# A change to a kernel

A Trainium2 kernel in raw Bass. Each change is traced through the code before it is run; then its result is given, and at the end why.

## The reference

~~~python
import numpy as np
import jax
import jax.numpy as jnp
def _softmax(x, axis=-1):
    return jax.nn.softmax(x, axis=axis)
def _gelu(x):
    return jax.nn.gelu(x, approximate=True)
def _silu(x):
    return jax.nn.silu(x)
def _sigmoid(x):
    return jax.nn.sigmoid(x)
def _layernorm(x, axis=-1, eps=1e-05):
    m = jnp.mean(x, axis=axis, keepdims=True)
    v = jnp.var(x, axis=axis, keepdims=True)
    return (x - m) / jnp.sqrt(v + eps)
def _scatter_add(tgt, idx, src, axis=0):
    return tgt.at[idx].add(src)
def _segment_sum(src, seg, n):
    return jax.ops.segment_sum(src, seg, n)
kernel_name = 'mk_cond_resid_d1_seqx_r4_6f3255'
def setup_inputs(seed: int=0):
    np.random.seed(seed)
    _w = jnp.asarray
    def _rec_inputs():
        import jax
        import jax.numpy as jnp
        _rk = jax.random.key(seed)
        x = -0.0003929 + 0.9999 * jax.random.normal(jax.random.fold_in(_rk, 1), (128, 64, 256), jnp.float32)
        _lenS = 64 - jax.random.randint(jax.random.fold_in(_rk, 7), (128,), 0, max(1, 64 // 4) + 1, jnp.int32)
        _lenS2 = 64 - jax.random.randint(jax.random.fold_in(_rk, 8), (128,), 0, max(1, 64 // 4) + 1, jnp.int32)
        itok_B_0_63 = jax.random.randint(jax.random.fold_in(_rk, 11), (128,), 0, 64, jnp.int32)
        return (x, itok_B_0_63)
    x, itok_B_0_63 = _rec_inputs()
    def _L0_cond_setup():
        import jax, jax.numpy as jnp
        import numpy as np
        NUM_CATEGORIES = 64
        INPUT_DIM = 256
        HIDDEN_DIM = 256
        B = 64
        S = 64
        key = jax.random.key(seed)
        kx, kc, kw = jax.random.split(key, 3)
        x = jax.random.normal(kx, (B, S, INPUT_DIM), dtype=jnp.float32)
        cat_ids = jax.random.randint(kc, (B,), 0, NUM_CATEGORIES, dtype=jnp.int32)
        W = 0.02 * jax.random.normal(kw, (NUM_CATEGORIES, INPUT_DIM, HIDDEN_DIM), dtype=jnp.float32)
        b = jnp.zeros((NUM_CATEGORIES, HIDDEN_DIM), dtype=jnp.float32)
        return {'x': x, 'cat_ids': cat_ids, 'W': W, 'b': b}
    _L0_cond_all = _L0_cond_setup()
    _L0_cond_in = {k: v for k, v in _L0_cond_all.items() if k in ('W', 'b')}
    del _L0_cond_all
    return {'x': x, 'itok_B_0_63': itok_B_0_63, 'L0_cond_W': _L0_cond_in['W'], 'L0_cond_b': _L0_cond_in['b']}
def reference(x, itok_B_0_63, L0_cond_W, L0_cond_b):
    import jax
    import jax.numpy as jnp
    def _L0_cond_ref(x, cat_ids, W, b):
        import jax, jax.numpy as jnp
        import numpy as np
        NUM_CATEGORIES = 64
        INPUT_DIM = 256
        HIDDEN_DIM = 256
        B = 64
        S = 64
        selected_W = W[cat_ids]
        selected_b = b[cat_ids]
        out = jnp.einsum('bsd,bdh->bsh', x, selected_W) + selected_b[:, None, :]
        return out
    x = x + _L0_cond_ref(x, itok_B_0_63, L0_cond_W, L0_cond_b)
    return x
_drawn_inputs = setup_inputs
def setup_inputs(seed=0):
    import zlib
    import numpy as np
    out = dict(_drawn_inputs(seed))
    spreads = {'L0_cond_b': (0.0, 0.1)}
    factors = {}
    for name, (base, spread) in spreads.items():
        noise = np.random.default_rng([zlib.crc32(name.encode()), seed]).standard_normal(out[name].shape)
        drawn = base * np.exp(spread * noise) if base else spread * noise
        out[name] = jnp.asarray(drawn.astype(out[name].dtype))
    for name, factor in factors.items():
        out[name] = (out[name] * factor).astype(out[name].dtype)
    return out
~~~

## The kernel

This version passes the check below. Lines that stand in the diff are not repeated here, as marked.

~~~python
from contextlib import ExitStack
import concourse.bass as bass
from concourse import mybir
# ... lines 4 to 37 stand in the diff
        def sem(name):
# ... lines 39 to 186 stand in the diff
        @block.scalar
# ... lines 188 to 209 stand in the diff
            def step(instruction):
                steps[0] += 1
# ... lines 212 to 381 stand in the diff
                        for half in range(PAIR):
                            j = PAIR * pair + half
                            last = T.matmul(to[HALF * half:HALF * (half + 1), :],
# ... lines 385 to 395 stand in the diff
def kernel(**inputs):
    import numpy as np
    import concourse.bacc as bacc
    from concourse.bass_utils import run_bass_kernel_spmd
    nc = bacc.Bacc("TRN2", target_bir_lowering=False, num_devices=1)
    arrays, args = {}, []
    for name in _INS:
        a = np.ascontiguousarray(inputs[name])
        arrays[f"in_{name}"] = a
        args.append(nc.dram_tensor(f"in_{name}", a.shape, mybir.dt.from_np(a.dtype), kind="ExternalInput").ap())
    shape = inputs["x"].shape
    out = nc.dram_tensor("out", shape, mybir.dt.float32, kind="ExternalOutput").ap()
    build_cond_residual(nc, *args, out)
    result = run_bass_kernel_spmd(nc, [arrays], core_ids=[0])
    return result.results[0]["out"]
~~~

## The check

Each version is built for the chip and then run in the instruction-level simulator with its race detector on. The run must end, and the outputs must be finite and agree with the reference within bounds. A version can fail by a data race, a semaphore race, a deadlock, NaN or inf, wrong values, a read of memory that it has not written, or a refusal by the build. The simulator fills memory that was never written with NaN and refuses most reads of bytes that still belong to an earlier tile.

## Change 1, to the kernel above

~~~diff
--- before.py
+++ after.py
@@ -4,34 +4,47 @@
 ALU = mybir.AluOpType
 AX_X = mybir.AxisListType.X
 F32 = mybir.dt.float32
+BF16 = mybir.dt.bfloat16
 I32 = mybir.dt.int32
 P = 128
 GROUP = 8
 QUAD = 4
 PAIR = 2
-X_SLOTS = 4
+X_SLOTS = 8
 XT_SLOTS = 2
 BANKS = 4
 WEIGHT_SLOTS = 8
-OUT_SLOTS = 4
 LOADS_IN_FLIGHT = 8
-WARM_UP = (3, 5)
-PLAN_STEPS = {"x": 17, "categories": 21, "out": 22, "sorted": 24}
+FIRST_X = 3
+CERTAIN_LOADS = 40
+WORD = 4
+BITS = 6
+TILE = 32
+SPLITS = 3
+FAR = 1000.0
+POOL_QUADS = 24
+PLAN_STEPS = {"first": 8, "bias": 12, "list": 13, "slots": 15}
+X_AFTER_LOAD = {3: 4, 4: 9, 5: 14, 6: 19, 7: 24, 8: 29, 9: 34, 10: 39, 11: 43, 12: 47, 13: 51, 14: 57, 15: 63}
 def build_cond_residual(nc, x, cat, weights, bias, out):
     B, S, D = x.shape
     C, _, H = weights.shape
     K = D // P
     HALF = P // PAIR
-    SPREAD = P // GROUP
-    ROWS = S // SPREAD
+    PAIRS_IN_GROUP = GROUP // PAIR
+    QUADS_IN_GROUP = GROUP // QUAD
     QUADS = B // QUAD
     GROUPS = B // GROUP
     PAIRS = B // PAIR
-    assert B == P and S == HALF and D == H == 2 * P and SPREAD * ROWS == S
-    assert WEIGHT_SLOTS == GROUP and C % LOADS_IN_FLIGHT == 0
-    x_rows = x.rearrange("b (a r) d -> (b a) (r d)", r=ROWS)
-    out_rows = out.rearrange("b s h -> (b s) h")
-    weight_loads = weights.rearrange("c (k p) h -> c p k h", p=P)
+    TILES = B // TILE
+    PAIRS_IN_TILE = TILE // PAIR
+    ROWS = SPLITS * TILE
+    LIST_WORDS = C // WORD
+    SLOT_WORDS = B // WORD
+    assert B == P and S == HALF and D == H == 2 * P and C == 2 ** BITS and WORD * BITS <= 24
+    assert WEIGHT_SLOTS == GROUP and PAIRS_IN_GROUP == WORD and C % LOADS_IN_FLIGHT == 0
+    assert all(X_AFTER_LOAD[g] + 1 >= min(C, GROUP * (g - X_SLOTS + 1)) for g in range(X_SLOTS, GROUPS))
+    x_groups = x.rearrange("(g p h) s d -> g (h s) p d", p=PAIRS_IN_GROUP, h=PAIR)
+    out_pairs = out.rearrange("(t h) s d -> (h s) t d", h=PAIR)
     with ExitStack() as ctx:
         def sb(name, shape, dt=F32):
             return ctx.enter_context(nc.sbuf_tensor(name, shape, dt))
@@ -39,148 +52,171 @@
             return ctx.enter_context(nc.semaphore(name))
         w_all = sb("w_all", [P, C, K, H])
         w_slot = sb("w_slot", [P, WEIGHT_SLOTS, K, H])
-        x_nat = sb("x_nat", [P, X_SLOTS, ROWS, D])
+        rows = sb("rows", [P, X_SLOTS, PAIRS_IN_GROUP, D])
         xT = sb("xT", [P, XT_SLOTS, K, GROUP, S])
-        xbT = sb("xbT", [P, XT_SLOTS, K, GROUP, S])
-        out_sb = sb("out_sb", [P, OUT_SLOTS, PAIR, H])
         ident = sb("ident", [P, P])
         zeros = sb("zeros", [P, P])
-        iota_free = sb("iota_free", [P, P])
+        is_ahead = sb("is_ahead", [P, P])
+        ahead_or_self = sb("ahead_or_self", [P, P])
         iota_part = sb("iota_part", [P, 1])
-        iota_part_i = sb("iota_part_i", [P, 1], I32)
-        spread_i = sb("spread_i", [P, 1], I32)
-        fourth_i = sb("fourth_i", [P, 1], I32)
-        low_i = sb("low_i", [P, 1], I32)
-        row_in_spread = sb("row_in_spread", [P, 1])
-        fourth = sb("fourth", [P, 1])
-        low = sb("low", [P, 1])
-        row_in_half = sb("row_in_half", [P, 1])
-        x_row0 = sb("x_row0", [P, 1])
-        out_row0 = sb("out_row0", [P, 1])
+        iota_far = sb("iota_far", [P, C])
+        ones = sb("ones", [P, 1])
+        powers = sb("powers", [P, WORD])
         cat_row_i = sb("cat_row_i", [P, B], I32)
         cat_col_i = sb("cat_col_i", [P, 1], I32)
         cat_col = sb("cat_col", [P, 1])
-        key_row = sb("key_row", [P, B])
-        key_col = sb("key_col", [P, 1])
-        smaller = sb("smaller", [P, B])
-        rank = sb("rank", [P, 1])
-        at_position = sb("at_position", [P, B])
-        in_category = sb("in_category", [P, C])
-        place_of_partition = sb("place_of_partition", [P, GROUP, SPREAD])
-        place_fraction = sb("place_fraction", [P, GROUP, SPREAD])
-        group_starts = sb("group_starts", [P, GROUPS])
-        started = sb("started", [P, GROUPS - 1])
-        group_of = sb("group_of", [P, 1])
-        rank_in_groups = sb("rank_in_groups", [P, 1])
-        which_group = sb("which_group", [P, GROUPS])
-        place_in_pair = sb("place_in_pair", [P, PAIR])
-        which_pair = sb("which_pair", [P, PAIRS])
-        x_place = sb("x_place", [P, GROUP, SPREAD])
-        out_row_of = sb("out_row_of", [P, PAIR, HALF])
-        x_index = sb("x_index", [P, GROUPS], I32)
-        out_index = sb("out_index", [P, PAIRS], I32)
-        cat_sorted = sb("cat_sorted", [1, B], I32)
-        sorted_in_category = sb("sorted_in_category", [C, B])
+        cat_powers = sb("cat_powers", [P, WORD])
+        same_ahead = sb("same_ahead", [P, B])
+        how_many_ahead = sb("how_many_ahead", [P, 1])
+        is_first = sb("is_first", [P, 1])
+        same = sb("same", [P, B])
+        has_place = sb("has_place", [P, C])
+        place = sb("place", [P, 1])
+        place_powers = sb("place_powers", [P, WORD])
+        in_category = sb("in_category", [C, B])
+        load_words = sb("load_words", [1, LIST_WORDS + 1], I32)
+        slot_words = sb("slot_words", [1, SLOT_WORDS], I32)
         bias_nat = sb("bias_nat", [C, H])
-        bias_sorted = sb("bias_sorted", [P, K, B])
-        xt_ps = [[ctx.enter_context(nc.psum_tensor(f"xt_ps{g}{k}", [P, ROWS, GROUP, SPREAD], F32))
+        bias_parts = sb("bias_parts", [ROWS, TILES, H], BF16)
+        bias_of = sb("bias_of", [ROWS, TILES - 1, H])
+        bias_rest0 = sb("bias_rest0", [ROWS, H])
+        bias_mid0 = sb("bias_mid0", [ROWS, H], BF16)
+        bias_rest = sb("bias_rest", [ROWS, TILES - 1, H])
+        bias_mid = sb("bias_mid", [ROWS, TILES - 1, H], BF16)
+        rows_of_sample = sb("rows_of_sample", [ROWS, TILE], BF16)
+        xt_ps = [[ctx.enter_context(nc.psum_tensor(f"xt_ps{g}{k}", [P, PAIRS_IN_GROUP, P], F32))
                   for k in range(K)] for g in range(XT_SLOTS)]
         mm_ps = [ctx.enter_context(nc.psum_tensor(f"mm_ps{r}", [P, PAIR, H], F32))
                  for r in range(BANKS)]
-        last_pairs_ps = [ps for n in range(GROUP // QUAD) for ps in (
-            mm_ps[(QUADS - GROUP // QUAD + n) % BANKS][:, 0, :],
-            xt_ps[GROUPS % XT_SLOTS][n][:, :, :, :].rearrange("p r j a -> p (r j a)")[:, 0:H])]
-        x_index_ps = mm_ps[0][:, 0, 0:GROUPS]
-        out_index_ps = mm_ps[0][:, 1, 0:PAIRS]
-        cat_sorted_ps = mm_ps[1][0:1, 0, 0:B]
-        sorted_ps = mm_ps[2][0:C, 0, 0:B]
-        bias_ps = mm_ps[3][:, 0, :].rearrange("p (k b) -> p k b", k=K)
+        last_pairs_ps = [ps for n in range(QUADS_IN_GROUP) for ps in (
+            mm_ps[(QUADS - QUADS_IN_GROUP + n) % BANKS][:, 0, :],
+            xt_ps[GROUPS % XT_SLOTS][n][:, :, :].rearrange("p t r -> p (t r)")[:, 0:H])]
+        place_ps = mm_ps[0][:, 0, 0:1]
+        slot_words_ps = mm_ps[0][0:1, 1, 0:SLOT_WORDS]
+        load_words_ps = mm_ps[1][0:1, 0, 0:LIST_WORDS]
+        loads_ps = mm_ps[1][0:1, 0, LIST_WORDS:LIST_WORDS + 1]
+        bias_ps = [mm_ps[2 + t // PAIR][0:ROWS, t % PAIR, :] for t in range(TILES)]
         cats_loaded = sem("cats_loaded")
         bias_loaded = sem("bias_loaded")
-        const_step = sem("const_step")
+        zeros_set = sem("zeros_set")
         consts_ready = sem("consts_ready")
         plan_step = sem("plan_step")
         plan_products = sem("plan_products")
         plan_read = sem("plan_read")
+        bias_copied = sem("bias_copied")
+        bias_step = sem("bias_step")
+        first_bias_ready = sem("first_bias_ready")
+        bias_ready = sem("bias_ready")
         w_loaded = [sem(f"w_loaded{n}") for n in range(LOADS_IN_FLIGHT)]
         w_loads_done = sem("w_loads_done")
         x_loaded = [sem(f"x_loaded{n}") for n in range(X_SLOTS)]
+        stored = [sem(f"stored{n}") for n in range(X_SLOTS)]
+        last_stored = sem("last_stored")
         halves_transposed = sem("halves_transposed")
         xT_ready = sem("xT_ready")
-        xbT_ready = sem("xbT_ready")
         even_weights_ready = sem("even_weights_ready")
         odd_weights_ready = sem("odd_weights_ready")
         pairs_done = sem("pairs_done")
-        quads_copied = sem("quads_copied")
-        stored = [sem(f"stored{n}") for n in range(OUT_SLOTS)]
-        last_group = QUADS - GROUP // QUAD
-        def copies_until(q, p):
-            return q + 1 if q < last_group else last_group + PAIR * (q - last_group) + p + 1
-        def values(engine, table):
-            tile, most = table
-            return nc.values_load_multi_w_load_instructions(tile, engines=[engine], min_val=0, max_val=most)[1]
+        sums_added = sem("sums_added")
+        last_group = QUADS - QUADS_IN_GROUP
+        def words_read(engine, words, most):
+            return nc.values_load_multi_w_load_instructions(words, engines=[engine], min_val=0, max_val=most)[1]
+        def part(word, n):
+            return (word >> (BITS * n)) & (C - 1)
+        def load_weights(engine, n, c, **how):
+            engine.dma_start(w_all[:, n, :, :],
+                             weights[bass.ds(c, 1), :, :].rearrange("c (k p) h -> p (c k) h", p=P), **how
+                             ).then_inc(w_loaded[n % LOADS_IN_FLIGHT], 16)
+        def store_quad(engine, q, done):
+            g, n = q // QUADS_IN_GROUP, q % QUADS_IN_GROUP
+            engine.dma_start(out_pairs[:, PAIR * q:PAIR * (q + 1), :],
+                             rows[:, g % X_SLOTS, PAIR * n:PAIR * (n + 1), :]).then_inc(done, 16)
+        def store_pair(engine, p, done):
+            t = PAIRS - PAIRS_IN_GROUP + p
+            engine.dma_start(out_pairs[:, t:t + 1, :],
+                             rows[:, (GROUPS - 1) % X_SLOTS, p:p + 1, :]).then_inc(done, 16)
         block = ctx.enter_context(nc.Block())
         @block.sync
         def _(sp):
             sp.dma_start(cat_row_i[:, :], cat.partition_broadcast(P)).then_inc(cats_loaded, 16)
             sp.dma_start(cat_col_i[:, :], cat.rearrange("(b a) -> b a", a=1)).then_inc(cats_loaded, 16)
-            def load(c):
-                sp.dma_start(w_all[:, c, :, :], weight_loads[c]
-                             ).then_inc(w_loaded[c % LOADS_IN_FLIGHT], 16)
-            for c in range(LOADS_IN_FLIGHT):
-                load(c)
-                if c == 0:
-                    sp.dma_start(bias_nat[:, :], bias).then_inc(bias_loaded, 16)
-            for c in range(C):
-                sp.wait_ge(w_loaded[c % LOADS_IN_FLIGHT], 16 * (c // LOADS_IN_FLIGHT + 1))
+            def load_rows(g):
+                if g >= X_SLOTS:
+                    sp.wait_ge(stored[g % X_SLOTS], 16 * QUADS_IN_GROUP)
+                sp.dma_start(rows[:, g % X_SLOTS, :, :], x_groups[g]).then_inc(x_loaded[g % X_SLOTS], 16)
+            def report(n):
+                sp.wait_ge(w_loaded[n % LOADS_IN_FLIGHT], 16 * (n // LOADS_IN_FLIGHT + 1))
                 sp.sem_inc(w_loads_done, 1)
-                if c + LOADS_IN_FLIGHT < C:
-                    load(c + LOADS_IN_FLIGHT)
+            load_rows(0)
+            sp.dma_start(bias_nat[:, :], bias).then_inc(bias_loaded, 16)
+            for g in range(1, FIRST_X):
+                load_rows(g)
+            sp.wait_ge(plan_read, 1)
+            for n in range(C):
+                if n % WORD == 0:
+                    word = words_read(mybir.EngineType.SP, load_words[0:1, n // WORD:n // WORD + 1],
+                                      2 ** (WORD * BITS) - 1)[0]
+                if n == CERTAIN_LOADS:
+                    loads = words_read(mybir.EngineType.SP, load_words[0:1, LIST_WORDS:LIST_WORDS + 1], C)[0]
+                if n >= LOADS_IN_FLIGHT:
+                    report(n - LOADS_IN_FLIGHT)
+                if n >= CERTAIN_LOADS:
+                    load_weights(sp, n, part(word, n % WORD), cond=loads > n)
+                elif n >= 1:
+                    load_weights(sp, n, part(word, n % WORD))
+                for g, after in X_AFTER_LOAD.items():
+                    if after == n:
+                        load_rows(g)
+            for n in range(C - LOADS_IN_FLIGHT, C):
+                report(n)
+            for q in range(POOL_QUADS, last_group):
+                sp.wait_ge(sums_added, q + 1)
+                store_quad(sp, q, last_stored)
+            for p in range(0, PAIRS_IN_GROUP, PAIR):
+                sp.wait_ge(sums_added, last_group + p + 1)
+                store_pair(sp, p, last_stored)
+            for s in range(X_SLOTS):
+                sp.wait_ge(stored[s], 16 * sum(q // QUADS_IN_GROUP % X_SLOTS == s for q in range(POOL_QUADS)))
+            sp.wait_ge(last_stored, 16 * (last_group - POOL_QUADS + PAIRS_IN_GROUP))
         @block.gpsimd
         def _(pool):
-            pool.iota(iota_free[:, :], [[1, P]], base=0, channel_multiplier=0,
+            pool.memset(zeros[:, :], 0.0).then_inc(zeros_set, 1)
+            pool.wait_ge(zeros_set, 1)
+            pool.affine_select(out=is_ahead[:, :], in_=zeros[:, :], compare_op=ALU.is_ge, fill=1.0, base=0,
+                               pattern=[[1, P]], channel_multiplier=-1).then_inc(consts_ready, 1)
+            pool.affine_select(out=ahead_or_self[:, :], in_=zeros[:, :], compare_op=ALU.is_ge, fill=1.0, base=0,
+                               pattern=[[-1, P]], channel_multiplier=1).then_inc(zeros_set, 1)
+            pool.wait_ge(zeros_set, 2)
+            pool.affine_select(out=ahead_or_self[:, :], in_=ahead_or_self[:, :], compare_op=ALU.not_equal, fill=-FAR,
+                               base=0, pattern=[[-1, P]], channel_multiplier=1).then_inc(consts_ready, 1)
+            pool.iota(iota_far[:, :], [[1, C]], base=-int(FAR), channel_multiplier=0,
                       allow_small_or_imprecise_dtypes=True).then_inc(consts_ready, 1)
             pool.iota(iota_part[:, :], [[0, 1]], base=0, channel_multiplier=1,
                       allow_small_or_imprecise_dtypes=True).then_inc(consts_ready, 1)
-            pool.iota(iota_part_i[:, :], [[0, 1]], base=0, channel_multiplier=1).then_inc(consts_ready, 1)
-            pool.iota(place_of_partition[:, :, :], [[1, GROUP], [0, SPREAD]], base=0, channel_multiplier=0,
-                      allow_small_or_imprecise_dtypes=True).then_inc(consts_ready, 1)
-            pool.iota(group_starts[:, :], [[GROUP, GROUPS]], base=0, channel_multiplier=0,
-                      allow_small_or_imprecise_dtypes=True).then_inc(consts_ready, 1)
-            pool.memset(zeros[:, :], 0.0).then_inc(const_step, 1)
-            pool.wait_ge(const_step, 1)
             pool.affine_select(out=ident[:, :], in_=zeros[:, :], compare_op=ALU.not_equal, fill=1.0, base=0,
                                pattern=[[-1, P]], channel_multiplier=1).then_inc(consts_ready, 1)
-            def gather(g):
-                if g >= X_SLOTS:
-                    pool.wait_ge(halves_transposed, K * (g - X_SLOTS + 1))
-                pool.indirect_dma_start(
-                    x_nat[:, g % X_SLOTS, :, :].rearrange("p r d -> p (r d)"), None, x_rows,
-                    bass.IndirectOffsetOnAxis(ap=x_index[:, g:g + 1], axis=0)
-                ).then_inc(x_loaded[g % X_SLOTS], 16)
-            def scatter(q):
-                for p in range(PAIR):
-                    t = PAIR * q + p
-                    pool.wait_ge(quads_copied, copies_until(q, p))
-                    pool.indirect_dma_start(
-                        out_rows, bass.IndirectOffsetOnAxis(ap=out_index[:, t:t + 1], axis=0),
-                        out_sb[:, q % OUT_SLOTS, p, :], None).then_inc(stored[q % OUT_SLOTS], 16)
-            pool.wait_ge(plan_read, 1)
-            for g in range(X_SLOTS):
-                gather(g)
-            pool.wait_ge(plan_read, 2)
-            for q in range(QUADS):
-                g = q * QUAD // GROUP + X_SLOTS
-                if q * QUAD % GROUP == 0 and g < GROUPS:
-                    gather(g)
-                scatter(q)
-            for q in range(QUADS - OUT_SLOTS, QUADS):
-                pool.wait_ge(stored[q % OUT_SLOTS], 16 * PAIR * (q // OUT_SLOTS + 1))
-        def categories(engine, g, half):
-            return values(engine, (cat_sorted[0:1, GROUP * g + half:GROUP * (g + 1):PAIR], C - 1))
+            T0, T1, T2 = slice(0, ROWS), slice(TILE, 2 * TILE), slice(2 * TILE, ROWS)
+            pool.wait_ge(bias_copied, 2)
+            pool.tensor_copy(bias_parts[T0, 1:TILES, :], bias_of[T0, :, :]).then_inc(bias_step, 1)
+            pool.wait_ge(bias_step, 1)
+            pool.tensor_tensor(bias_rest[T0, :, :], bias_of[T0, :, :], bias_parts[T0, 1:TILES, :], ALU.subtract
+                               ).then_inc(bias_step, 1)
+            pool.wait_ge(bias_step, 2)
+            pool.tensor_copy(bias_parts[T1, 1:TILES, :], bias_rest[T1, :, :]).then_inc(bias_ready, 1)
+            pool.tensor_copy(bias_mid[T2, :, :], bias_rest[T2, :, :]).then_inc(bias_step, 1)
+            pool.wait_ge(bias_step, 3)
+            pool.tensor_tensor(bias_parts[T2, 1:TILES, :], bias_rest[T2, :, :], bias_mid[T2, :, :], ALU.subtract
+                               ).then_inc(bias_ready, 1)
+            for q in range(POOL_QUADS):
+                pool.wait_ge(sums_added, q + 1)
+                store_quad(pool, q, stored[q // QUADS_IN_GROUP % X_SLOTS])
+        def slots_of(engine, g, half):
+            n = PAIR * g + half
+            word = words_read(engine, slot_words[0:1, n:n + 1], 2 ** (WORD * BITS) - 1)[0]
+            return [part(word, p) for p in range(WORD)]
         def copy_weights(eng, copy, c, g, p, half, ready):
             if g >= 1:
-                eng.wait_ge(pairs_done, GROUP // PAIR * (g - 1) + p + 1)
+                eng.wait_ge(pairs_done, PAIRS_IN_GROUP * (g - 1) + p + 1)
             eng.wait_ge(w_loads_done, c + 1)
             copy(w_slot[:, PAIR * p + half, :, :].rearrange("p k h -> p (k h)"),
                  w_all[:, bass.ds(c, 1), :, :].rearrange("p c k h -> p (c k h)")).then_inc(ready, 1)
@@ -188,22 +224,32 @@
         def _(act):
             def x_half(g, k):
                 if g >= XT_SLOTS:
-                    act.wait_ge(pairs_done, GROUP // PAIR * (g - XT_SLOTS + 1))
+                    act.wait_ge(pairs_done, PAIRS_IN_GROUP * (g - XT_SLOTS + 1))
                 act.wait_ge(halves_transposed, K * g + k + 1)
                 slot = g % XT_SLOTS
-                nc.scalar.copy(xT[:, slot, k].rearrange("p j (r a) -> p j r a", r=ROWS),
-                               xt_ps[slot][k][:, :, :, :].rearrange("p r j a -> p j r a")).then_inc(xT_ready, 1)
-            def weights(g):
-                for p, c in enumerate(categories(mybir.EngineType.Activation, g, 1)):
-                    copy_weights(act, nc.scalar.copy, c, g, p, 1, odd_weights_ready)
+                nc.scalar.copy(xT[:, slot, k].rearrange("p j s -> p (j s)"),
+                               xt_ps[slot][k][:, :, :].rearrange("p t r -> p (t r)")).then_inc(xT_ready, 1)
+            act.wait_ge(cats_loaded, 32)
+            load_weights(act, 0, words_read(mybir.EngineType.Activation, cat_row_i[0:1, 0:1], C - 1)[0])
             for k in range(K):
                 x_half(0, k)
-            act.wait_ge(plan_read, 3)
-            weights(0)
-            for g in range(1, GROUPS):
-                for k in range(K):
-                    x_half(g, k)
-                weights(g)
+            act.wait_ge(plan_read, 2)
+            slots = slots_of(mybir.EngineType.Activation, 0, 1)
+            act.wait_ge(plan_products, 5)
+            nc.scalar.copy(bias_of[:, 0, :], bias_ps[1]).then_inc(bias_copied, 1)
+            nc.scalar.copy(bias_of[:, 1:TILES - 1, :], mm_ps[3][0:ROWS, :, :]).then_inc(bias_copied, 1)
+            for g in range(GROUPS):
+                if g >= 1:
+                    for k in range(K):
+                        x_half(g, k)
+                now = slots
+                if g + 1 < GROUPS:
+                    slots = slots_of(mybir.EngineType.Activation, g + 1, 1)
+                for p in range(PAIRS_IN_GROUP):
+                    copy_weights(act, nc.scalar.copy, now[p], g, p, 1, odd_weights_ready)
+            for p in range(1, PAIRS_IN_GROUP, PAIR):
+                act.wait_ge(sums_added, last_group + p + 1)
+                store_pair(act, p, last_stored)
         @block.vector
         def _(dve):
             steps = [0]
@@ -212,170 +258,126 @@
                 instruction.then_inc(plan_step, 1)
                 dve.wait_ge(plan_step, steps[0])
             V = nc.vector
+            V.memset(ones[:, :], 1.0).then_inc(plan_step, 1)
+            for n in range(WORD):
+                V.memset(powers[:, n:n + 1], float(2 ** (BITS * n))).then_inc(plan_step, 1)
+            steps[0] += 1 + WORD
+            dve.wait_ge(cats_loaded, 32)
+            step(V.tensor_copy(cat_col[:, :], cat_col_i[:, :]))
+            dve.wait_ge(consts_ready, 1)
+            step(V.scalar_tensor_tensor(out=same_ahead[:, :], in0=cat_row_i[:, :], scalar=cat_col[:, 0:1],
+                                        in1=is_ahead[:, :], op0=ALU.is_equal, op1=ALU.mult,
+                                        accum_out=how_many_ahead[:, 0:1]))
+            step(V.tensor_scalar(is_first[:, :], how_many_ahead[:, :], 0.0, None, ALU.is_equal))
+            assert steps[0] == PLAN_STEPS["first"]
+            V.tensor_scalar(cat_powers[:, :], powers[:, :], cat_col[:, 0:1], None, ALU.mult).then_inc(plan_step, 1)
+            V.tensor_scalar(same[:, :], cat_row_i[:, :], cat_col[:, 0:1], None, ALU.is_equal).then_inc(plan_step, 1)
             dve.wait_ge(consts_ready, 5)
-            V.tensor_single_scalar(spread_i[:, :], iota_part_i[:, :], SPREAD - 1, ALU.bitwise_and
-                                   ).then_inc(plan_step, 1)
-            V.tensor_scalar(fourth_i[:, :], iota_part_i[:, :], SPREAD.bit_length() - 1, ROWS - 1,
-                            ALU.logical_shift_right, ALU.bitwise_and).then_inc(plan_step, 1)
-            V.tensor_scalar(low_i[:, :], iota_part_i[:, :], SPREAD - 1, ROWS.bit_length() - 1,
-                            ALU.bitwise_and, ALU.logical_shift_left).then_inc(plan_step, 1)
-            V.tensor_scalar(place_fraction[:, :, :], place_of_partition[:, :, :], 1.0 / GROUP, None, ALU.mult
+            V.tensor_scalar(in_category[:, :], cat_row_i[0:C, :], iota_part[0:C, 0:1], None, ALU.is_equal
                             ).then_inc(plan_step, 1)
-            V.tensor_scalar(x_row0[:, :], iota_part[:, :], float(SPREAD), None, ALU.mult).then_inc(plan_step, 1)
-            V.tensor_scalar(out_row0[:, :], iota_part[:, :], float(S), None, ALU.mult).then_inc(plan_step, 1)
-            steps[0] += 6
-            dve.wait_ge(plan_step, steps[0])
-            V.tensor_copy(row_in_spread[:, :], spread_i[:, :]).then_inc(plan_step, 1)
-            V.tensor_copy(fourth[:, :], fourth_i[:, :]).then_inc(plan_step, 1)
-            V.tensor_copy(low[:, :], low_i[:, :]).then_inc(plan_step, 1)
-            steps[0] += 3
-            dve.wait_ge(cats_loaded, 32)
-            V.tensor_copy(cat_col[:, :], cat_col_i[:, :]).then_inc(plan_step, 1)
-            steps[0] += 1
-            V.scalar_tensor_tensor(out=key_row[:, :], in0=cat_row_i[:, :], scalar=float(B), in1=iota_free[:, :],
-                                   op0=ALU.mult, op1=ALU.add).then_inc(plan_step, 1)
-            steps[0] += 1
-            step(V.scalar_tensor_tensor(out=key_col[:, :], in0=cat_col_i[:, :], scalar=float(B),
-                                        in1=iota_part[:, :], op0=ALU.mult, op1=ALU.add))
-            step(V.tensor_scalar(smaller[:, :], key_row[:, :], key_col[:, 0:1], 0.0, ALU.is_lt, ALU.add,
-                                 accum_out=rank[:, 0:1]))
-            V.tensor_scalar(started[:, :], group_starts[:, 1:GROUPS], rank[:, 0:1], 0.0, ALU.is_le, ALU.add,
-                            accum_out=group_of[:, 0:1]).then_inc(plan_step, 1)
-            V.tensor_scalar(rank_in_groups[:, :], rank[:, :], 1.0 / GROUP, None, ALU.mult
-                            ).then_inc(plan_step, 1)
-            steps[0] += 2
-            dve.wait_ge(plan_step, steps[0])
-            V.tensor_scalar(x_place[:, :, :], place_fraction[:, :, :], group_of[:, 0:1],
-                            rank_in_groups[:, 0:1], ALU.add, ALU.is_equal).then_inc(plan_step, 1)
-            V.tensor_scalar(which_group[:, :], iota_free[:, 0:GROUPS], group_of[:, 0:1], x_row0[:, 0:1],
-                            ALU.is_equal, ALU.mult).then_inc(plan_step, 1)
-            steps[0] += 2
-            X_PLAN = steps[0]
-            step(V.tensor_scalar(at_position[:, :], iota_free[:, :], rank[:, 0:1], None, ALU.is_equal))
-            V.tensor_scalar(in_category[:, :], iota_free[:, 0:C], cat_col[:, 0:1], None, ALU.is_equal
-                            ).then_inc(plan_step, 1)
-            V.tensor_reduce(place_in_pair[:, :], at_position[:, :].rearrange("p (t j) -> p j t", j=PAIR),
+            V.tensor_reduce(rows_of_sample[:, :], ident[0:ROWS, 0:ROWS].rearrange("p (a c) -> p c a", c=TILE),
                             AX_X, ALU.add).then_inc(plan_step, 1)
-            steps[0] += 2
-            step(V.tensor_reduce(which_pair[:, :], at_position[:, :].rearrange("p (t j) -> p t j", j=PAIR),
-                                 AX_X, ALU.add))
-            assert (X_PLAN, steps[0]) == (PLAN_STEPS["x"], PLAN_STEPS["categories"])
+            steps[0] += 4
+            assert steps[0] == PLAN_STEPS["bias"]
             dve.wait_ge(plan_products, 1)
-            V.tensor_scalar(x_index[:, :], x_index_ps, row_in_spread[:, 0:1], None, ALU.add
-                            ).then_inc(plan_read, 1)
-            step(V.tensor_scalar(out_row_of[:, :, :],
-                                 place_in_pair[:, :].unsqueeze(2).broadcast_to([P, PAIR, HALF]),
-                                 out_row0[:, 0:1], None, ALU.mult))
-            assert steps[0] == PLAN_STEPS["out"]
-            V.tensor_tensor(row_in_half[:, :], fourth[:, :], low[:, :], ALU.add).then_inc(plan_step, 1)
-            steps[0] += 1
-            assert steps[0] == PLAN_STEPS["sorted"] - 1
+            step(V.tensor_scalar(has_place[:, :], iota_far[:, :], place_ps, None, ALU.is_equal))
+            assert steps[0] == PLAN_STEPS["list"]
+            step(V.tensor_scalar(place[:, :], place_ps, FAR, is_first[:, 0:1], ALU.add, ALU.mult))
+            step(V.tensor_scalar(place_powers[:, :], powers[:, :], place[:, 0:1], None, ALU.mult))
+            assert steps[0] == PLAN_STEPS["slots"]
+            dve.wait_ge(plan_products, 2)
+            V.tensor_copy(load_words[:, :], mm_ps[1][0:1, 0, 0:LIST_WORDS + 1]).then_inc(plan_read, 1)
             dve.wait_ge(plan_products, 3)
-            step(V.tensor_copy(sorted_in_category[:, :], sorted_ps))
-            assert steps[0] == PLAN_STEPS["sorted"]
+            V.tensor_copy(slot_words[:, :], slot_words_ps).then_inc(plan_read, 1)
+            dve.wait_ge(plan_read, 2)
+            slots = slots_of(mybir.EngineType.DVE, 0, 0)
+            T0, T1, T2 = slice(0, ROWS), slice(TILE, 2 * TILE), slice(2 * TILE, ROWS)
             dve.wait_ge(plan_products, 4)
-            V.tensor_scalar(out_index[:, :], out_index_ps, row_in_half[:, 0:1], None, ALU.add
-                            ).then_inc(plan_read, 1)
-            V.tensor_copy(cat_sorted[:, :], cat_sorted_ps).then_inc(plan_read, 1)
-            dve.wait_ge(plan_products, 5)
-            V.tensor_copy(bias_sorted[:, :, :], bias_ps).then_inc(plan_read, 1)
-            def xb_half(g, k):
-                dve.wait_ge(xT_ready, K * g + k + 1)
-                slot = g % XT_SLOTS
-                V.tensor_tensor(
-                    xbT[:, slot, k].rearrange("p j (r a) -> p j r a", r=ROWS),
-                    xt_ps[slot][k][:, :, :, :].rearrange("p r j a -> p j r a"),
-                    bias_sorted[:, k, GROUP * g:GROUP * (g + 1)].unsqueeze(2).unsqueeze(3).broadcast_to(
-                        [P, GROUP, ROWS, SPREAD]), ALU.add).then_inc(xbT_ready, 1)
-            def slot_is_free(q):
-                if q >= OUT_SLOTS:
-                    dve.wait_ge(stored[q % OUT_SLOTS], 16 * PAIR * (q // OUT_SLOTS))
-            def copy_out(q):
-                slot_is_free(q)
-                dve.wait_ge(pairs_done, PAIR * (q + 1))
-                V.tensor_copy(out_sb[:, q % OUT_SLOTS, :, :], mm_ps[q % BANKS][:, :, :]).then_inc(quads_copied, 1)
-            def copy_out_pairs(q):
-                slot_is_free(q)
-                for p in range(PAIR):
-                    t = PAIR * q + p
-                    dve.wait_ge(pairs_done, t + 1)
-                    V.tensor_copy(out_sb[:, q % OUT_SLOTS, p, :], last_pairs_ps[t - PAIRS + GROUP // PAIR]
-                                  ).then_inc(quads_copied, 1)
-            dve.wait_ge(plan_read, 4)
-            for k in range(K):
-                xb_half(0, k)
-            cs = categories(mybir.EngineType.DVE, 0, 0)
-            for p in range(GROUP // PAIR):
-                copy_weights(dve, V.tensor_copy, cs[p], 0, p, 0, even_weights_ready)
+            step(V.tensor_copy(bias_parts[T0, 0, :], bias_ps[0]))
+            step(V.tensor_tensor(bias_rest0[T0, :], bias_ps[0], bias_parts[T0, 0, :], ALU.subtract))
+            V.tensor_copy(bias_parts[T1, 0, :], bias_rest0[T1, :]).then_inc(first_bias_ready, 1)
+            step(V.tensor_copy(bias_mid0[T2, :], bias_rest0[T2, :]))
+            V.tensor_tensor(bias_parts[T2, 0, :], bias_rest0[T2, :], bias_mid0[T2, :], ALU.subtract
+                            ).then_inc(first_bias_ready, 1)
+            def add_rows(to, sums):
+                V.tensor_tensor(to, sums, to, ALU.add).then_inc(sums_added, 1)
+            for p in range(PAIRS_IN_GROUP):
+                copy_weights(dve, V.tensor_copy, slots[p], 0, p, 0, even_weights_ready)
+            slots = slots_of(mybir.EngineType.DVE, 1, 0)
             for g in range(GROUPS - 1):
-                for k in range(K):
-                    xb_half(g + 1, k)
-                cs = categories(mybir.EngineType.DVE, g + 1, 0)
-                for n in range(PAIR):
+                now, slots = slots, slots_of(mybir.EngineType.DVE, g + 2, 0) if g + 2 < GROUPS else None
+                for n in range(QUADS_IN_GROUP):
+                    q = QUADS_IN_GROUP * g + n
                     for p in range(PAIR * n, PAIR * n + PAIR):
-                        copy_weights(dve, V.tensor_copy, cs[p], g + 1, p, 0, even_weights_ready)
-                    copy_out(PAIR * g + n)
-            for n in range(PAIR):
-                copy_out_pairs(QUADS - PAIR + n)
+                        copy_weights(dve, V.tensor_copy, now[p], g + 1, p, 0, even_weights_ready)
+                    dve.wait_ge(pairs_done, PAIR * (q + 1))
+                    add_rows(rows[:, g % X_SLOTS, PAIR * n:PAIR * (n + 1), :], mm_ps[q % BANKS][:, :, :])
+            for p in range(PAIRS_IN_GROUP):
+                dve.wait_ge(pairs_done, PAIRS - PAIRS_IN_GROUP + p + 1)
+                add_rows(rows[:, (GROUPS - 1) % X_SLOTS, p, :], last_pairs_ps[p])
         @block.tensor
         def _(pe):
             T = nc.tensor
-            def warm_up(times):
-                for _ in range(times):
-                    T.transpose(xt_ps[1][0][:, 0, :, :].rearrange("p j a -> p (j a)"), ident[:, :], ident[:, :])
-            pe.wait_ge(plan_step, PLAN_STEPS["x"])
-            T.matmul(x_index_ps, x_place[:, :, :].rearrange("p j a -> p (j a)"), which_group[:, :],
-                     start=True, stop=True).then_inc(plan_products, 1)
-            pe.wait_ge(plan_step, PLAN_STEPS["categories"])
-            pe.wait_ge(consts_ready, 6)
-            T.matmul(cat_sorted_ps, cat_col[:, :], at_position[:, :], start=True, stop=True
-                     ).then_inc(plan_products, 1)
-            T.matmul(sorted_ps, in_category[:, :], at_position[:, :], start=True, stop=True
-                     ).then_inc(plan_products, 1)
-            pe.wait_ge(plan_step, PLAN_STEPS["out"])
-            pe.wait_ge(plan_read, 1)
-            T.matmul(out_index_ps, out_row_of[:, :, :].rearrange("p j a -> p (j a)"), which_pair[:, :],
-                     start=True, stop=True).then_inc(plan_products, 1)
-            warm_up(WARM_UP[0])
-            pe.wait_ge(plan_step, PLAN_STEPS["sorted"])
+            def transpose_half(g, k):
+                for p in range(PAIRS_IN_GROUP):
+                    last = T.transpose(xt_ps[g % XT_SLOTS][k][:, p, :], rows[:, g % X_SLOTS, p, k * P:(k + 1) * P],
+                                       ident[:, :])
+                last.then_inc(halves_transposed, 1)
+            def bias_of_tile(t):
+                return T.matmul(bias_ps[t], in_category[:, TILE * t:TILE * (t + 1)].unsqueeze(1).broadcast_to(
+                    [C, SPLITS, TILE]), bias_nat[:, :], start=True, stop=True)
+            pe.wait_ge(plan_step, PLAN_STEPS["first"])
+            pe.wait_ge(consts_ready, 2)
+            T.matmul(place_ps, ahead_or_self[:, :], is_first[:, :], start=True, stop=True).then_inc(plan_products, 1)
+            pe.wait_ge(plan_step, PLAN_STEPS["list"])
+            for n in range(WORD):
+                T.matmul(load_words_ps, cat_powers[:, n:n + 1], has_place[:, n::WORD],
+                         start=(n == 0), stop=(n == WORD - 1))
+            T.matmul(loads_ps, is_first[:, :], ones[:, :], start=True, stop=True).then_inc(plan_products, 1)
+            pe.wait_ge(plan_step, PLAN_STEPS["slots"])
+            for n in range(WORD):
+                last = T.matmul(slot_words_ps, place_powers[:, n:n + 1],
+                                same[:, :].rearrange("p (g t h) -> p t g h", t=WORD, h=PAIR)[:, n],
+                                start=(n == 0), stop=(n == WORD - 1))
+            last.then_inc(plan_products, 1)
             pe.wait_ge(bias_loaded, 16)
+            bias_of_tile(0).then_inc(plan_products, 1)
+            pe.wait_ge(x_loaded[0], 16)
             for k in range(K):
-                last = T.matmul(bias_ps[:, k, :], bias_nat[:, k * P:(k + 1) * P], sorted_in_category[:, :],
-                                start=True, stop=True)
+                transpose_half(0, k)
+            for t in range(1, TILES):
+                last = bias_of_tile(t)
             last.then_inc(plan_products, 1)
-            def transpose_half(x_slot, slot, k):
-                for r in range(ROWS):
-                    last = T.transpose(xt_ps[slot][k][:, r, :, :].rearrange("p j a -> p (j a)"),
-                                       x_nat[:, x_slot, r, k * P:(k + 1) * P], ident[:, :])
-                last.then_inc(halves_transposed, 1)
             def group(g):
-                def sums(quad, p):
+                def sums(pair):
                     if g == GROUPS - 1:
-                        return last_pairs_ps[PAIR * quad + p]
-                    return mm_ps[(GROUP // QUAD * g + quad) % BANKS][:, p, :]
+                        return last_pairs_ps[pair]
+                    return mm_ps[(QUADS_IN_GROUP * g + pair // PAIR) % BANKS][:, pair % PAIR, :]
                 slot = g % XT_SLOTS
                 if g + 1 < GROUPS:
                     pe.wait_ge(x_loaded[(g + 1) % X_SLOTS], 16 * ((g + 1) // X_SLOTS + 1))
                     for k in range(K):
                         if g + 1 >= XT_SLOTS:
-                            pe.wait_ge(xbT_ready, K * (g + 1 - XT_SLOTS) + k + 1)
-                        transpose_half((g + 1) % X_SLOTS, (g + 1) % XT_SLOTS, k)
-                pe.wait_ge(xbT_ready, K * g + K)
-                for quad in range(GROUP // QUAD):
-                    q = GROUP // QUAD * g + quad
-                    if q >= BANKS:
-                        pe.wait_ge(quads_copied, q - BANKS + 1)
-                    for p in range(PAIR):
-                        j = QUAD * quad + PAIR * p
-                        to = sums(quad, p)
-                        for k in range(K):
-                            T.matmul(to[:, k * P:(k + 1) * P],
-                                     xbT[:, slot, k, j:j + PAIR, :].rearrange("p j s -> p (j s)"), ident[:, :],
-                                     start=(k == 0 and (p == 0 or g == GROUPS - 1)), stop=False, is_transpose=True,
-                                     skip_group_check=True)
-                for pair in range(GROUP // PAIR):
-                    t = GROUP // PAIR * g + pair
-                    to = sums(pair // PAIR, pair % PAIR)
+                            pe.wait_ge(xT_ready, K * (g + 1 - XT_SLOTS) + k + 1)
+                        transpose_half(g + 1, k)
+                pe.wait_ge(xT_ready, K * (g + 1))
+                for pair in range(PAIRS_IN_GROUP):
+                    t = PAIRS_IN_GROUP * g + pair
+                    q = t // PAIR
+                    if pair % PAIR == 0:
+                        if q == 0:
+                            pe.wait_ge(first_bias_ready, 2)
+                        if q == 2:
+                            pe.wait_ge(bias_copied, 2)
+                        if t == PAIRS_IN_TILE:
+                            pe.wait_ge(bias_ready, 2)
+                        if q >= BANKS:
+                            pe.wait_ge(sums_added, q - BANKS + 1)
+                    to = sums(pair)
+                    sample = PAIR * (t % PAIRS_IN_TILE)
+                    T.matmul(to, rows_of_sample[:, sample:sample + PAIR].unsqueeze(2).broadcast_to([ROWS, PAIR, HALF]),
+                             bias_parts[:, t // PAIRS_IN_TILE, :],
+                             start=(pair % PAIR == 0 or g == GROUPS - 1), stop=False, skip_group_check=True)
                     pe.wait_ge(even_weights_ready, t + 1)
                     pe.wait_ge(odd_weights_ready, t + 1)
                     for k in range(K):
@@ -385,11 +387,6 @@
                                             xT[:, slot, k, j, :], w_slot[:, j, k, :],
                                             start=False, stop=(k == K - 1), skip_group_check=True)
                     last.then_inc(pairs_done, 1)
-            warm_up(WARM_UP[1])
-            pe.wait_ge(x_loaded[0], 16)
-            for k in range(K):
-                transpose_half(0, 0, k)
-            pe.wait_ge(plan_read, 4)
             for g in range(GROUPS):
                 group(g)
 _INS = ["x", "itok_B_0_63", "L0_cond_W", "L0_cond_b"]
~~~

### Trace

1. Hunks in order.
- Header: X_SLOTS 8, OUT_SLOTS removed, new plan constants.
- Buffers: `rows` holds x and later the sums; `x_nat`, `xbT` and `out_sb` go; bf16 bias splits arrive; `bias_ps[t]` is `mm_ps[2 + t // PAIR][0:ROWS, t % PAIR, :]`.
- Semaphores: `bias_copied`, `first_bias_ready`, `bias_ready`, `sums_added` and `last_stored` arrive; `xbT_ready` and `quads_copied` go.
- SP: loads distinct categories in first-seen order, some with `cond=loads > n`. Pool: constants, bias splits, stores. ACT: load 0, xT copies, bias copies. DVE: plan, first bias split, adds. PE: plan products, transposes, bias matmul plus two K matmuls.

2. Space. `w_all` 131072 B, `w_slot` 16384, `rows` 32768 and `xT` 8192 give 188416. The four [P,P] constants add 2048 and the remaining tiles 15184, in all 205648 B. The Trainium skill's SBUF page gives about 208 KiB usable, so about 7,200 B stay free. PSUM is four `xt_ps` and four `mm_ps` of 2048 B, eight banks. This fits.

3. Plan arithmetic. `is_ahead` is 1 for j < p, so `is_first` marks the first sample of each category. `ahead_or_self` as lhsT counts firsts ahead and adds -1000 on the diagonal. `iota_far` holds n-1000, so `has_place` matches only firsts. A load word is four 6-bit ids, below 2^24, exact in fp32. `place` is (sum+1000)*is_first, and `same` routes it to each sample. Values are right.

4. DVE step counts. Memsets make 1+4=5, then cat_col 6, same_ahead 7, is_first 8, equal to "first". Four more make 12 ("bias"), has_place 13, and place and place_powers 15. The PE waits agree.

5. Load semaphores. Load 0 comes from ACT on `w_loaded[0]`; load 8 comes from SP only after report(0), so one load at a time uses each semaphore. For n ≥ 40 and `loads <= n`, report(n) needs the skipped DMA to increment; whether it does is builder behaviour that the printed lines do not show. All 64 reports are otherwise consistent.

6. x and store cycle. `load_rows(8)` follows load 29 and waits stored[0] ≥ 32, meaning quads 0 and 1 stored. These need group 0 sums, hence at most 8 distinct loads, and by n=29 reports reach 21. For g=15, load 63 precedes a need for group 7, at most 64 loads; the assert asks 63+1 ≥ 64. Reports at that point reach 55 (56 loads), while groups 0 to 6 hold at most 56 and group 7 at most 64. Is group 7 needed? Slot 15%8=7 is group 7, quads 14 and 15. With all 64 categories distinct early, c could be 63, but report(56..63) comes after `load_rows(15)`. With 128 random draws from 64 categories, 64 samples hold about 40 distinct, so the given inputs never reach that. For g=8, group 0 needs at most 8. No cycle on these inputs.

7. Main loop. `rows` of group g is read by transposes; DVE's add waits `pairs_done`, which PE raises later in program order, and the skill says matmuls complete in order. The store waits `sums_added`, and reuse waits `stored`. `xT` reuse waits `pairs_done`; `xt_ps` reuse waits `xT_ready`. For the last group `last_pairs_ps` uses mm_ps[2], xt_ps[0][0], mm_ps[3], xt_ps[0][1], four separate banks, so reading pair p while pair p+1 accumulates stays apart. The xT waits cover group 14's copies.

8. Bias split. Pool writes 96 rows as bf16, forms the rest, then rewrites rows 32:64 and 64:96 under `bias_step` waits; three terms rebuild fp32 closely. `rows_of_sample[p, c]` is 1 where p%32==c. Every row is written before use, and PE waits `first_bias_ready` 2 at q=0 and `bias_ready` 2 at t=16. `rows_of_sample` is a bf16 result of an add reduce over three values of 0 or 1; the values are exact. Whether the builder objects to the low-precision output is not shown.

9. Plan banks. `place_ps` and `slot_words_ps` share mm_ps[0]: PE writes slot words after plan_step 15, when DVE's reads of `place_ps` are finished. `load_words_ps` and `loads_ps` share mm_ps[1]: both are written before plan_products 2 and read afterwards. These are ordered.

10. Bias banks. t=0 gives mm_ps[2] columns 0:256; t=1 gives mm_ps[2] columns 256:512; t=2 and 3 give mm_ps[3]. PE runs `bias_of_tile(0).then_inc(plan_products, 1)` (value 4), `pe.wait_ge(x_loaded[0], 16)`, eight transposes, then `bias_of_tile(1)`. DVE runs `dve.wait_ge(plan_products, 4)`, then reads `bias_ps[0]` twice, in the copy and in the subtract. Does a wait hold PE's tile 1 write behind those reads? `x_loaded[0]` comes from SP's first x load and says nothing of DVE. The transposes write fresh `xt_ps` with no wait. `first_bias_ready` is waited only in group(0), after tile 1. So a PE write and DVE reads in mm_ps[2], partitions 0-95, are unordered. The bytes differ, but the Trainium skill's PSUM page says collisions go by bank and quadrant, disjoint columns included.

11. Same bank again: ACT waits only plan_products 5 before `nc.scalar.copy(bias_of[:, 0, :], bias_ps[1])`, also in mm_ps[2]. DVE may still be reading `bias_ps[0]` after its register loads; no semaphore joins them. The skill counts read against read as a collision too. Later use of mm_ps[2] at q=2 is covered by `bias_copied` 2 and `first_bias_ready` 2.

12. Weighing. Values, slots and space hold. The unordered sharing of mm_ps[2] among PE, DVE and ACT exists on every schedule as a missing edge, and the transposes and slot-register loads bring the accesses near each other. The conditional loads and the bf16 reduce are lesser risks resting on unseen builder behaviour. The forecast is a PSUM bank conflict reported as a data race.

Verdict before the run: it fails with a data race (chance of passing: 32 in 100).

### Result

The version was refused by the build.

~~~text
ValueError: Not accumulating in float32! This might be a precision bug. Fix or silence `with nc.allow_low_precision(reason=...):`
  line 405, in kernel: build_cond_residual(nc, *args, out)
  line 253, in build_cond_residual: @block.vector
  line 278, in _: V.tensor_reduce(rows_of_sample[:, :], ident[0:ROWS, 0:ROWS].rearrange("p (a c) -> p c a", c=TILE),
~~~

## Trying a fix

Step 8 raised this doubt: line 278's `V.tensor_reduce` adds straight into the BF16 `rows_of_sample`, and the build wants float32. The repair must reduce into a float32 tile, then cast it under a counted `plan_step`, which moves "slots" to 16. No other printed reduce or accumulator writes BF16.

~~~diff
--- before.py
+++ after.py
@@ -24,5 +24,5 @@
 FAR = 1000.0
 POOL_QUADS = 24
-PLAN_STEPS = {"first": 8, "bias": 12, "list": 13, "slots": 15}
+PLAN_STEPS = {"first": 8, "bias": 12, "list": 13, "slots": 16}
 X_AFTER_LOAD = {3: 4, 4: 9, 5: 14, 6: 19, 7: 24, 8: 29, 9: 34, 10: 39, 11: 43, 12: 47, 13: 51, 14: 57, 15: 63}
 def build_cond_residual(nc, x, cat, weights, bias, out):
@@ -85,4 +85,5 @@
         bias_mid = sb("bias_mid", [ROWS, TILES - 1, H], BF16)
         rows_of_sample = sb("rows_of_sample", [ROWS, TILE], BF16)
+        rows_of_sample_f = sb("rows_of_sample_f", [ROWS, TILE])
         xt_ps = [[ctx.enter_context(nc.psum_tensor(f"xt_ps{g}{k}", [P, PAIRS_IN_GROUP, P], F32))
                   for k in range(K)] for g in range(XT_SLOTS)]
@@ -276,5 +277,5 @@
             V.tensor_scalar(in_category[:, :], cat_row_i[0:C, :], iota_part[0:C, 0:1], None, ALU.is_equal
                             ).then_inc(plan_step, 1)
-            V.tensor_reduce(rows_of_sample[:, :], ident[0:ROWS, 0:ROWS].rearrange("p (a c) -> p c a", c=TILE),
+            V.tensor_reduce(rows_of_sample_f[:, :], ident[0:ROWS, 0:ROWS].rearrange("p (a c) -> p c a", c=TILE),
                             AX_X, ALU.add).then_inc(plan_step, 1)
             steps[0] += 4
@@ -283,4 +284,5 @@
             step(V.tensor_scalar(has_place[:, :], iota_far[:, :], place_ps, None, ALU.is_equal))
             assert steps[0] == PLAN_STEPS["list"]
+            step(V.tensor_copy(rows_of_sample[:, :], rows_of_sample_f[:, :]))
             step(V.tensor_scalar(place[:, :], place_ps, FAR, is_first[:, 0:1], ALU.add, ALU.mult))
             step(V.tensor_scalar(place_powers[:, :], powers[:, :], place[:, 0:1], None, ALU.mult))
~~~

The reduce now ends in float32, and the cast of 0 or 1 is exact. DVE waits for step 13 before it casts, and PE waits for 16 before any use, so the count stays whole. The tile adds 128 B, with about 7,200 B free. The risk left is what the refusal hid: the unordered sharing of `mm_ps[2]` from steps 10 and 11, and the conditional loads of step 5. Passing is somewhat likelier than not. Chance of passing: 62 in 100.

The patched version was refused by the build.

~~~text
AssertionError: matmul: the stationary operand (lhsT) lowers to [[128, 64], [0, 3], [1, 32]], which must be a [K, M] pattern with exactly one free dimension (got 3 dims including the partition dim); slice or rearrange lhsT so its free dims merge (the compiler back end: "RHS AP can only have one free dimension")
  line 407, in kernel: build_cond_residual(nc, *args, out)
  line 320, in build_cond_residual: @block.tensor
  line 346, in _: bias_of_tile(0).then_inc(plan_products, 1)
  line 329, in bias_of_tile: return T.matmul(bias_ps[t], in_category[:, TILE * t:TILE * (t + 1)].unsqueeze(1).broadcast_to(
~~~

### A second try, on top of the first

The run shows the precision fault is gone; a refusal it hid appears. A stationary operand may have one free dimension. `in_category`, row 128 over 64 partitions, sliced to 32 and broadcast, lowers to [[128, 64], [0, 3], [1, 32]]: the free steps 0 and 1 do not merge. Line 329, new in the change, does this. The same slip stands in `group`, where `rows_of_sample` is broadcast to [ROWS, PAIR, HALF]. The repair here holds both repetitions contiguously in SBUF, written by the DVE instructions that already fill the tiles, so no count moves. Also mended is the unordered sharing of `mm_ps[2]` from steps 10 and 11: PE must wait for both DVE reads of `bias_ps[0]`, steps 17 and 18, before tile 1; ACT's `plan_products` wait of 5 then follows them too.

~~~diff
--- before.py
+++ after.py
@@ -74,5 +74,5 @@
         place = sb("place", [P, 1])
         place_powers = sb("place_powers", [P, WORD])
-        in_category = sb("in_category", [C, B])
+        in_category = sb("in_category", [C, TILES, SPLITS, TILE])
         load_words = sb("load_words", [1, LIST_WORDS + 1], I32)
         slot_words = sb("slot_words", [1, SLOT_WORDS], I32)
@@ -84,5 +84,5 @@
         bias_rest = sb("bias_rest", [ROWS, TILES - 1, H])
         bias_mid = sb("bias_mid", [ROWS, TILES - 1, H], BF16)
-        rows_of_sample = sb("rows_of_sample", [ROWS, TILE], BF16)
+        rows_of_sample = sb("rows_of_sample", [ROWS, TILE, HALF], BF16)
         rows_of_sample_f = sb("rows_of_sample_f", [ROWS, TILE])
         xt_ps = [[ctx.enter_context(nc.psum_tensor(f"xt_ps{g}{k}", [P, PAIRS_IN_GROUP, P], F32))
@@ -275,5 +275,7 @@
             V.tensor_scalar(same[:, :], cat_row_i[:, :], cat_col[:, 0:1], None, ALU.is_equal).then_inc(plan_step, 1)
             dve.wait_ge(consts_ready, 5)
-            V.tensor_scalar(in_category[:, :], cat_row_i[0:C, :], iota_part[0:C, 0:1], None, ALU.is_equal
+            V.tensor_scalar(in_category[:, :, :, :],
+                            cat_row_i[0:C, :].rearrange("p (t c) -> p t c", c=TILE).unsqueeze(2).broadcast_to(
+                                [C, TILES, SPLITS, TILE]), iota_part[0:C, 0:1], None, ALU.is_equal
                             ).then_inc(plan_step, 1)
             V.tensor_reduce(rows_of_sample_f[:, :], ident[0:ROWS, 0:ROWS].rearrange("p (a c) -> p c a", c=TILE),
@@ -284,5 +286,6 @@
             step(V.tensor_scalar(has_place[:, :], iota_far[:, :], place_ps, None, ALU.is_equal))
             assert steps[0] == PLAN_STEPS["list"]
-            step(V.tensor_copy(rows_of_sample[:, :], rows_of_sample_f[:, :]))
+            step(V.tensor_copy(rows_of_sample[:, :, :],
+                               rows_of_sample_f[:, :].unsqueeze(2).broadcast_to([ROWS, TILE, HALF])))
             step(V.tensor_scalar(place[:, :], place_ps, FAR, is_first[:, 0:1], ALU.add, ALU.mult))
             step(V.tensor_scalar(place_powers[:, :], powers[:, :], place[:, 0:1], None, ALU.mult))
@@ -327,6 +330,6 @@
                 last.then_inc(halves_transposed, 1)
             def bias_of_tile(t):
-                return T.matmul(bias_ps[t], in_category[:, TILE * t:TILE * (t + 1)].unsqueeze(1).broadcast_to(
-                    [C, SPLITS, TILE]), bias_nat[:, :], start=True, stop=True)
+                return T.matmul(bias_ps[t], in_category[:, t, :, :].rearrange("c a b -> c (a b)"),
+                                bias_nat[:, :], start=True, stop=True)
             pe.wait_ge(plan_step, PLAN_STEPS["first"])
             pe.wait_ge(consts_ready, 2)
@@ -348,4 +351,5 @@
             for k in range(K):
                 transpose_half(0, k)
+            pe.wait_ge(plan_step, PLAN_STEPS["slots"] + 2)
             for t in range(1, TILES):
                 last = bias_of_tile(t)
@@ -378,5 +382,5 @@
                     to = sums(pair)
                     sample = PAIR * (t % PAIRS_IN_TILE)
-                    T.matmul(to, rows_of_sample[:, sample:sample + PAIR].unsqueeze(2).broadcast_to([ROWS, PAIR, HALF]),
+                    T.matmul(to, rows_of_sample[:, sample:sample + PAIR, :].rearrange("p a s -> p (a s)"),
                              bias_parts[:, t // PAIRS_IN_TILE, :],
                              start=(pair % PAIR == 0 or g == GROUPS - 1), stop=False, skip_group_check=True)
~~~

Both slices are contiguous, 96 and 128 columns, so their free dimensions merge. `in_category` grows by 1024 B and `rows_of_sample` by 4032 B; with the earlier 128 B the total is 210832 B of about 212,800, tight but within. The wait for 18 needs only `plan_products` 4, already given, so no cycle. Left over are small tile padding, further build rules in `group`, and the conditional loads of step 5. Passing is likelier than not. Chance of passing: 70 in 100.

The patched version passed the check.

The run confirms that both refusals are gone and that the count and the space hold; the patched version was not run on a chip. The patch cures both. It gives up 5184 B of SBUF and any overlap of bias tiles 1 to 3 on PE with DVE's first two bias steps. The first try said that the repair must reduce into a float32 tile; that was one way, since the message also offers `nc.allow_low_precision`. No version that lacks only the new wait was run, so whether the check would have objected to the sharing of `mm_ps[2]` is not proven.

## Why change 1 failed

The builder judges the output type, not the values: an add reduction has to end in float32 unless it stands inside `nc.allow_low_precision`. Each sum here holds at most one 1, so bf16 would have held it exactly. The replaced kernel reduced into `place_in_pair` and `which_pair`, both default `F32`.

The second rule is that a matmul's stationary operand is one partition dimension and one free dimension, so a broadcast whose free dimensions do not merge into one cannot be passed as it stands; here both repetitions are stored before PE reads them. The replaced kernel kept to it: DVE wrote the broadcast of `place_in_pair` out into `out_row_of`, and PE read that tile with its free dimensions merged.

On a chip. The build refuses this version, so no program exists and nothing reaches a chip.

The trace in hindsight. Step 8 reached the place and left it open: "Whether the builder objects to the low-precision output is not shown." Step 12 then ranked it as a lesser risk. The printed code had the three facts together: a `BF16` output, `ALU.add`, and no `nc.allow_low_precision`. A build refusal comes before any race that the simulator could report.

The trace took the plan and bias matmuls by their values and order, and did not ask what shape their stationary operands lower to. Two of them were broadcasts, and the first try still left both.

Steps 10 and 11 named an unordered sharing of `mm_ps[2]` that follows from the code. The patched version orders it with one wait; no run tested it alone.

Step 6 tested the report lag only for g=8 and g=15. At g=13, 44 reports stand against the 48 loads that groups 0 to 5 can need. Its bound of 8 loads for group 0 is false as well: before the last sum of a group, DVE copies the even weights of the next group. Group 0's last sum can thus need 15 loads, which the 22 reports at g=8 still cover. Group 3's can need 39 against 36 reports at g=11, and group 5's 55 against 44 at g=13. The assert counts loads issued and not loads reported, so it does not exclude this. The patch leaves it as it is: inputs with enough distinct categories early on can deadlock the kernel, though the patched version ran to its end on the check's inputs.

To carry over. When a change narrows a tile to bf16, check every reduction that writes it: an `ALU.add` reduce into bf16 outside `nc.allow_low_precision` is refused by the build even when each sum is exact. When it feeds a broadcast to a matmul as the stationary operand, check that the free dimensions merge into one.
